# A change to a kernel

A Trainium2 kernel in Tile for eight cores. Each change is traced through the code before it is run; then its result is given, and at the end why.

## The inputs

From the reference program:

~~~python
kernel_name = 'mk_decoder_postln_d1_seqx_r4_370b8a'
~~~

The reference program's inputs, by name, type and shape, before any split over the cores:

~~~text
x: bfloat16 [2, 512, 1024]
ctx_4096: bfloat16 [2, 1024, 1024]
L0_attn_w_q: bfloat16 [1024, 4096]
L0_attn_w_k: bfloat16 [1024, 1024]
L0_attn_w_v: bfloat16 [1024, 1024]
L0_attn_w_o: bfloat16 [4096, 1024]
L0_attn_w_lq: bfloat16 [1024, 256]
L0_attn_w_lk: bfloat16 [256, 4096]
L0_attn_w_lv: bfloat16 [1024, 4096]
L0_attn_w_lo: bfloat16 [4096, 1024]
L0_xattn_x1_scale: bfloat16 [1]
L0_xattn_x1_zp: bfloat16 [1]
L0_xattn_x2_scale: bfloat16 [1]
L0_xattn_x2_zp: bfloat16 [1]
L0_ffn_weight: bfloat16 [1024, 1024]
~~~

## The kernel

This version passes the check below.

~~~python
import numpy as np
import ml_dtypes
import concourse.bass as bass
import concourse.tile as tile
from concourse import mybir
from concourse.libnrt import PhysicalAddress, get_dma_mask_from_physical, logical_to_physical_core_id
BF = mybir.dt.bfloat16
F32 = mybir.dt.float32
ALU = mybir.AluOpType
ACTF = mybir.ActivationFunctionType
AX = mybir.AxisListType
MAGIC = 12582912.0
GROUPS = [list(range(8))]
ALL = ("core_a", "core_b", "hbm")
def input_shard_spec():
    return {
        "ctx_4096": ("core_a", None, None),
        "L0_attn_w_q": (None, ALL),
        "L0_attn_w_k": (None, ALL),
        "L0_attn_w_v": (None, ALL),
        "L0_attn_w_o": (ALL, None),
        "L0_attn_w_lk": (None, ALL),
        "L0_attn_w_lv": (None, ALL),
        "L0_attn_w_lo": (ALL, None),
    }
def _constants():
    bf = ml_dtypes.bfloat16
    ident = np.eye(128, dtype=np.float32)
    i = np.arange(128)
    mask = np.zeros((128, 512), np.float32)
    mask[:, 384:] = np.where(i[None, :] > i[:, None], -1e30, 0.0)
    sel = np.zeros((128, 8, 128), np.float32)
    for r in range(8):
        for p in range(16):
            for tu in range(8):
                sel[r * 16 + p, tu, tu * 16 + p] = 1.0
    inv = 1.0 / 10000.0 ** (np.arange(0, 128, 2, dtype=np.float32) / 128.0)
    fr = np.outer(np.arange(512, dtype=np.float32), inv)
    emb = np.concatenate([fr, fr], -1).T
    cos = np.cos(emb)
    sin = np.sin(emb)
    sin[:64] *= -1.0
    sc = 1.0 / np.sqrt(128.0)
    sin = np.roll(sin, 64, 0)
    rope = np.stack([cos * sc, sin * sc, cos, sin], 1)
    cst = np.concatenate(
        [ident, mask, sel.reshape(128, 1024), rope.reshape(128, 2048)], 1
    )
    return cst.astype(np.float32).astype(bf)
def kernel(tc: tile.TileContext, ins: dict, outs: list) -> None:
    nc = tc.nc
    out = outs[0]
    x = ins["x"]
    cst_d = nc.inline_tensor(_constants(), name="cst")
    pid = nc.gpsimd.partition_id()
    import contextlib
    with contextlib.ExitStack() as st:
        cp = st.enter_context(tc.tile_pool(name="const", bufs=1))
        wk = st.enter_context(tc.tile_pool(name="work", bufs=2))
        ps = st.enter_context(tc.tile_pool(name="psum", bufs=2, space=bass.MemoryType.PSUM))
        def one(shape, name, dt=BF, tag=None):
            return cp.tile(shape, dt, name=name, tag=tag or name, bufs=1)
        cst = one([128, 640], "cst_sb")
        ident = cst[:, 0:128]
        mask = cst[:, 128:640]
        xs = [one([128, 1024], f"x0_{i}") for i in range(4)]
        warm = one([128, 512], "warm")
        nc.vector.memset(warm[:], 0.0)
        nc.scalar.dma_start(out=cst[:, 0:128], in_=cst_d[:, 0:128])
        for i in range(4):
            eng = nc.scalar if i == 2 else nc.sync
            eng.dma_start(out=xs[i][:], in_=x[0, i * 128 : (i + 1) * 128, :])
        wq = one([128, 8, 512], "wq")
        wqr = ins["L0_attn_w_q"].rearrange("(k p) n -> p k n", p=128)
        nc.scalar.dma_start(out=wq[:, :, 0:256], in_=wqr[:, :, 0:256])
        wkk = one([128, 8, 128], "wkk")
        nc.sync.dma_start(out=wkk[:], in_=ins["L0_attn_w_k"].rearrange("(k p) n -> p k n", p=128))
        xown = one([128, 1024], "xown")
        xv = x.rearrange("b (tu c p) d -> b c tu p d", c=4, p=16)
        nc.gpsimd.dma_start(
            out=xown[:],
            in_=xv[bass.ds(pid // 4, 1), bass.ds(pid % 4, 1), :, :, :].rearrange("b c tu p d -> (b c tu) p d"),
        )
        x1own = one([128, 512], "x1own")
        nc.gpsimd.dma_start(
            out=x1own[:],
            in_=x[1, :, :].rearrange("(i p) (g d) -> i g p d", p=128, g=2)[
                bass.ds(pid // 2, 1), bass.ds(pid % 2, 1), :, :
            ].rearrange("i g p d -> (i g p) d"),
        )
        wown = one([128, 1024], "wown")
        nc.gpsimd.dma_start(
            out=wown[:],
            in_=ins["L0_ffn_weight"].rearrange("(c p) n -> c p n", p=128)[bass.ds(pid, 1), :, :].rearrange(
                "c p n -> (c p) n"
            ),
        )
        nc.gpsimd.dma_start(out=cst[:, 128:640], in_=cst_d[:, 128:640])
        scl_b = one([128, 4], "sclb")
        for i, n in enumerate(["L0_xattn_x1_scale", "L0_xattn_x1_zp", "L0_xattn_x2_scale", "L0_xattn_x2_zp"]):
            nc.gpsimd.dma_start(out=scl_b[:, i : i + 1], in_=ins[n][:].partition_broadcast(128))
        rope = one([128, 4, 512], "rope")
        nc.scalar.dma_start(out=rope[:], in_=cst_d[:, 1664:3712].rearrange("p (a n) -> p a n", a=4))
        wlq = one([128, 8, 256], "wlq")
        nc.sync.dma_start(out=wlq[:], in_=ins["L0_attn_w_lq"].rearrange("(k p) n -> p k n", p=128))
        nc.sync.dma_start(out=wq[:, :, 256:512], in_=wqr[:, :, 256:512])
        wv = one([128, 8, 128], "wv")
        nc.sync.dma_start(out=wv[:], in_=ins["L0_attn_w_v"].rearrange("(k p) n -> p k n", p=128))
        wlv = [one([128, 4, 512], f"wlv{i}") for i in range(2)]
        wlvr = ins["L0_attn_w_lv"].rearrange("(k p) n -> p k n", p=128)
        for i in range(2):
            nc.sync.dma_start(out=wlv[i][:], in_=wlvr[:, 4 * i : 4 * i + 4, :])
        wlk = one([128, 2, 512], "wlk")
        nc.sync.dma_start(out=wlk[:], in_=ins["L0_attn_w_lk"].rearrange("(k p) n -> p k n", p=128))
        lqmine = one([128, 256], "lqmine")
        lqall = one([128, 8, 256], "lqall")
        wmine = one([128, 2], "wmine")
        wall = one([128, 8, 2], "wall")
        xT0 = one([128, 8, 512], "xT0")
        xT1mine = one([128, 4, 128], "xT1mine")
        xT1 = one([128, 4, 2, 4, 128], "xT1")
        qT = [one([128, 4, 512], f"qT{b}") for b in range(2)]
        kT = [one([128, 512], f"kT{b}") for b in range(2)]
        lkT = [one([128, 4, 512], f"lkT{b}") for b in range(2)]
        vv = [one([128, 4, 128], f"v{b}") for b in range(2)]
        lvv = [one([128, 4, 512], f"lv{b}") for b in range(2)]
        aT = [one([128, 8, 2, 2, 64], f"aT{t}") for t in range(4)]
        recv = [[one([128, 1024], f"rc{t}_{u}") for u in range(2)] for t in range(3)]
        pieces = [slice(0, 512), slice(512, 768), slice(768, 1024)]
        width = [512, 256, 256]
        recv3 = [one([128, 2 * w], f"rc3_{i}") for i, w in enumerate(width)]
        coll_scope = contextlib.ExitStack()
        coll = coll_scope.enter_context(
            tc.collective(
                replica_groups=GROUPS,
                shared_outs=[lqall[:], xT1[:], wall[:]] + [r[:] for rt in recv + [recv3] for r in rt],
                sems=12,
            )
        )
        sems = coll.sems
        def transpose_into(dst, src, split=False, hold=None, early=False):
            n = src.shape[-1] // 128
            if early:
                pt = ps.tile([128, 8, 128], BF, name="xp", tag="s", bufs=4)
            else:
                pt = ps.tile([128, 8, 128], BF, name="xp", tag="pp")
            for k in range(n):
                tp = nc.tensor.transpose(pt[:, k, :], src[:, k * 128 : (k + 1) * 128], ident)
                if k == 0 and hold:
                    after(tp, hold)
            d = n // 2 if split else n
            marks["xT"] = nc.vector.tensor_copy(out=dst[:, 0:d, :], in_=pt[:, 0:d, :])
            if split:
                nc.scalar.copy(out=dst[:, d:n, :], in_=pt[:, d:n, :])
        def xr(b, k):
            return xT0[:, k, :] if b == 0 else xT1[:, :, k // 4, k % 4, :]
        def xl(b, k, i):
            return xT0[:, k, i * 128 : (i + 1) * 128] if b == 0 else xT1[:, i, k // 4, k % 4, :]
        def keep_warm(n, lhsT, rhs, key=None):
            scr = ps.tile([128, 512], F32, name="scr", tag="pp")
            for i in range(n):
                mm = nc.tensor.matmul(scr[:], lhsT=lhsT, rhs=rhs, start=True, stop=True)
                if key:
                    after(mm, key)
        def mm_acc(o, pairs, hold=None):
            n = len(pairs)
            for i, (l, r) in enumerate(pairs):
                mm = nc.tensor.matmul(o, lhsT=l, rhs=r, start=i == 0, stop=i == n - 1)
                if i == 0 and hold:
                    after(mm, hold)
                marks["mm"] = mm
        marks = {}
        def after(inst, key):
            tc.add_manual_dep(
                inst.ins,
                marks[key].ins.name,
                mybir.DependencyInfo(mybir.DependencyClass.NoSync, mybir.DependencyReason.DATA),
                reason="spread side work",
            )
        def own_lq():
            xoT = one([128, 8, 128], "xoT")
            transpose_into(xoT[:], xown, hold="mm")
            for m in range(2):
                pp = ps.tile([128, 512], F32, name="pp", tag="pp")
                mm_acc(pp[:, 0:128], [(wlq[:, k, m * 128 : (m + 1) * 128], xoT[:, k, :]) for k in range(8)])
                nc.vector.tensor_copy(out=lqmine[:, m * 128 : (m + 1) * 128], in_=pp[:, 0:128])
            inc = coll.remote_dma_broadcast_einops(
                lqall[:], lqmine[:], remote_sem=sems[0], repeat="R p f -> S p R f"
            )
            marks["lq"] = coll.last_trigger
            coll.wait_inc(sems[0], inc, acquire=[lqall[:]])
        def own_wmax():
            for m in range(2):
                red = nc.vector.tensor_reduce(
                    out=wmine[:, m : m + 1], in_=wown[:, m * 512 : (m + 1) * 512],
                    axis=AX.X, op=ALU.max, apply_absolute_value=True,
                )
                after(red, "rope")
            inc = coll.remote_dma_broadcast_einops(
                wall[:], wmine[:], remote_sem=sems[10], repeat="R p f -> S p R f"
            )
            coll.wait_inc(sems[10], inc, acquire=[wall[:]])
        def rope_out(dst, pp, scaled, b, t1_engine=None):
            raw = wk.tile([128, 512], BF, name="raw", tag="raw", bufs=4)
            t1 = wk.tile([128, 512], BF, name="t1", tag="t1", bufs=3)
            t2 = wk.tile([128, 512], BF, name="t2", tag="t2", bufs=3)
            nc.scalar.copy(out=raw[:], in_=pp)
            c = 0 if scaled else 2
            (t1_engine or nc.gpsimd).tensor_mul(out=t1[:], in0=raw[:], in1=rope[:, c, :])
            if b == 0:
                for o, i in ((slice(0, 64), slice(64, 128)), (slice(64, 128), slice(0, 64))):
                    nc.vector.tensor_mul(out=t2[o, :], in0=raw[i, :], in1=rope[i, c + 1, :])
                sw = t2
            else:
                nc.vector.tensor_mul(out=t2[:], in0=raw[:], in1=rope[:, c + 1, :])
                sw = wk.tile([128, 512], BF, name="sw", tag="sw", bufs=3)
                nc.sync.dma_start(out=sw[0:64, :], in_=t2[64:128, :])
                marks["sw"] = nc.sync.dma_start(out=sw[64:128, :], in_=t2[0:64, :])
            marks["rope"] = nc.vector.tensor_add(out=dst, in0=t1[:], in1=sw[:])
        def transpose_x():
            keep_warm(6, warm[:, 0:128], warm[:])
            for i in range(4):
                transpose_into(xT0[:, :, i * 128 : (i + 1) * 128], xs[i], i == 3, None, True)
        def share_x1():
            transpose_into(xT1mine[:], x1own, hold="mm")
            inc = coll.remote_dma_broadcast_einops(
                xT1[:].rearrange("p i g k f -> p (i g) (k f)"), xT1mine[:].rearrange("p k f -> p (k f)"),
                remote_sem=sems[11], repeat="R p f -> S p R f",
            )
            marks["x1"] = coll.last_trigger
            coll.wait_inc(sems[11], inc, acquire=[xT1[:]])
        def proj_psum(b):
            if b == 0:
                return ps.tile([128, 512], F32, name="s", tag="s", bufs=4)
            return ps.tile([128, 512], F32, name="pp", tag="pp")
        def proj_k(b):
            pp = proj_psum(b)
            mm_acc(pp[:], [(wkk[:, k, :], xr(b, k)) for k in range(8)])
            rope_out(kT[b][:], pp[:], False, b)
        def proj_q(b, h):
            pp = proj_psum(b)
            mm_acc(pp[:], [(wq[:, k, h * 128 : (h + 1) * 128], xr(b, k)) for k in range(8)])
            rope_out(qT[b][:, h, :], pp[:], True, b)
        def proj_v(b):
            pv = ps.tile([128, 4, 128], F32, name="pp", tag="pp")
            for i in range(4):
                mm_acc(pv[:, i, :], [(xl(b, k, i), wv[:, k, :]) for k in range(8)])
            nc.scalar.copy(out=vv[b][:], in_=pv[:])
        def proj_lv(b, i, hold=None):
            pp = ps.tile([128, 512], F32, name="pp", tag="pp")
            mm_acc(pp[:], [(xl(b, k, i), wlv[k // 4][:, k % 4, :]) for k in range(8)], hold)
            nc.scalar.copy(out=lvv[b][:, i, :], in_=pp[:])
        def latent_k(b):
            lqv = lqall[:, 4 * b : 4 * b + 4, 0:256].rearrange("p c (m tu q) -> p m tu c q", m=2, tu=8)
            for h in range(4):
                pp = proj_psum(b)
                mm_acc(pp[:], [(wlk[:, m, h * 128 : (h + 1) * 128], lqv[:, m]) for m in range(2)])
                rope_out(lkT[b][:, h, :], pp[:], False, b, nc.vector if (b, h) == (0, 0) else None)
            marks["lk", b] = marks["mm"]
        def attention(b, t, hold=None):
            n = (t + 1) * 128
            for hp in range(2):
                pv = ps.tile([128, 2, 2, 128], F32, name="pv", tag="pv", bufs=1)
                for hh in range(2):
                    h = hp * 2 + hh
                    s = [ps.tile([128, 512], F32, name="s", tag="s", bufs=4) for y in range(2)]
                    qt = qT[b][:, h, t * 128 : (t + 1) * 128]
                    for y in range(2):
                        kk = kT[b][:, 0:n] if y == 0 else lkT[b][:, h, 0:n]
                        marks["pe", b, t, h] = nc.tensor.matmul(s[y][:, 0:n], lhsT=qt, rhs=kk, start=True, stop=True)
                        if hold:
                            after(marks["pe", b, t, h], hold)
                    nm = wk.tile([128, 2], F32, name="nm", tag="nm", bufs=4)
                    sn = wk.tile([128, 2, 512], F32, name="sn", tag="sn", bufs=3)
                    for y in range(2):
                        nc.vector.tensor_tensor_reduce(
                            out=sn[:, y, 0:n], in0=s[y][:, 0:n], in1=mask[:, 512 - n : 512], scale=-1.0,
                            scalar=3.0e38, op0=ALU.add, op1=ALU.min, accum_out=nm[:, y : y + 1],
                        )
                    p = wk.tile([128, 2, 512], BF, name="p", tag="p", bufs=3)
                    sm = wk.tile([128, 2], F32, name="sm", tag="sm", bufs=4)
                    rs = wk.tile([128, 2], F32, name="rs", tag="rs", bufs=4)
                    for y in range(2):
                        marks["act", b, t, h] = nc.scalar.activation(
                            out=p[:, y, 0:n], in_=sn[:, y, 0:n], func=ACTF.Exp,
                            bias=nm[:, y : y + 1], scale=-1.0, accum_out=sm[:, y : y + 1],
                        )
                    nc.vector.reciprocal(out=rs[:], in_=sm[:])
                    marks["pool"] = nc.gpsimd.tensor_scalar(
                        out=p[:, 0, 0:n], in0=p[:, 0, 0:n], scalar1=rs[:, 0:1], scalar2=0.0, op0=ALU.mult, op1=ALU.add
                    )
                    nc.vector.tensor_scalar(
                        out=p[:, 1, 0:n], in0=p[:, 1, 0:n], scalar1=rs[:, 1:2], scalar2=None, op0=ALU.mult
                    )
                    pt = ps.tile([128, 2, 512], BF, name="tp", tag="pt", bufs=1)
                    for y in range(2):
                        for j in range(t + 1):
                            nc.tensor.transpose(
                                pt[:, y, j * 128 : (j + 1) * 128], p[:, y, j * 128 : (j + 1) * 128], ident
                            )
                    pts = wk.tile([128, 2, 512], BF, name="pts", tag="pts", bufs=3)
                    marks["dve", b, t, h] = nc.vector.tensor_copy(out=pts[:, :, 0:n], in_=pt[:, :, 0:n])
                    for y in range(2):
                        mm_acc(
                            pv[:, y, hh, :],
                            [
                                (
                                    vv[b][:, j, :] if y == 0 else lvv[b][:, j, h * 128 : (h + 1) * 128],
                                    pts[:, y, j * 128 : (j + 1) * 128],
                                )
                                for j in range(t + 1)
                            ],
                        )
                for y in range(2):
                    nc.scalar.copy(
                        out=aT[t][:, 4 * y + 2 * hp : 4 * y + 2 * hp + 2, :, b, :],
                        in_=pv[:, y].rearrange("p h (u q) -> p h u q", u=2),
                    )
        held = []
        def oproj(t, hold={}):
            for u in range(2):
                os_ = wk.tile([128, 1024], BF, name="os", tag="os", bufs=3)
                for nh in range(2):
                    pp = ps.tile([128, 512], F32, name="pp", tag="pp")
                    for k in range(8):
                        mm = nc.tensor.matmul(
                            pp[:], lhsT=aT[t][:, k, u].rearrange("p b q -> p (b q)"),
                            rhs=wo[:, k, nh * 512 : (nh + 1) * 512], start=k == 0, stop=k == 7,
                        )
                        if k == 0 and (u, nh) in hold:
                            held.append((mm, hold[u, nh]))
                    nc.scalar.copy(out=os_[:, nh * 512 : (nh + 1) * 512], in_=pp[:])
                sem = sems[1 + 2 * t + u]
                inc = coll.remote_dma_broadcast_einops(
                    recv[t][u][:], os_[:], remote_sem=sem, rearrange="R (S p) n -> S (R p) n"
                )
                coll.wait_inc(sem, inc, acquire=[recv[t][u][:]])
        def oproj_last():
            for i, w in enumerate(width):
                os_ = wk.tile([128, 1024], BF, name="os", tag="os", bufs=3)
                for u in range(2):
                    pp = ps.tile([128, 512], F32, name="pp", tag="pp")
                    mm_acc(
                        pp[:, 0:w],
                        [(aT[3][:, k, u].rearrange("p b q -> p (b q)"), wo[:, k, pieces[i]]) for k in range(8)],
                    )
                    dst = os_[:, u * w : (u + 1) * w]
                    if u == 1 and i > 1:
                        nc.vector.tensor_copy(out=dst, in_=pp[:, 0:w])
                    else:
                        nc.scalar.copy(out=dst, in_=pp[:, 0:w])
                inc = coll.remote_dma_broadcast_einops(
                    recv3[i][:], os_[:, 0 : 2 * w], remote_sem=sems[7 + i], rearrange="R (S p) n -> S (R p) n"
                )
                coll.wait_inc(sems[7 + i], inc, acquire=[recv3[i][:]])
            return os_
        transpose_x()
        proj_q(0, 0)
        proj_q(0, 1)
        proj_k(0)
        own_lq()
        proj_q(0, 2)
        share_x1()
        proj_q(0, 3)
        wo = one([128, 8, 1024], "wo")
        for i, n in enumerate(["L0_attn_w_o", "L0_attn_w_lo"]):
            wr = ins[n].rearrange("(k p) n -> p k n", p=128)
            for j in range(2):
                ld = nc.gpsimd.dma_start(out=wo[:, 4 * i + 2 * j : 4 * i + 2 * j + 2, :], in_=wr[:, 2 * j : 2 * j + 2, :])
                after(ld, "x1")
        sel = one([128, 8, 128], "sel")
        ld = nc.gpsimd.dma_start(out=sel[:], in_=cst_d[:, 640:1664].rearrange("p (a m) -> p a m", a=8))
        after(ld, "x1")
        proj_v(0)
        latent_k(0)
        proj_lv(0, 0)
        proj_lv(0, 1, ("lk", 0))
        proj_k(1)
        marks["k1"] = marks["mm"]
        attention(0, 0, "k1")
        own_wmax()
        proj_lv(0, 2)
        attention(0, 1)
        latent_k(1)
        proj_q(1, 0)
        proj_q(1, 1)
        attention(0, 2)
        proj_lv(0, 3)
        proj_q(1, 2)
        proj_q(1, 3)
        attention(0, 3)
        proj_v(1)
        proj_lv(1, 0)
        attention(1, 0)
        ctx = [one([128, 4, 1024], "ctx0", tag="xT0"), one([128, 4, 1024], "ctx1", tag="wq")]
        cr = ins["ctx_4096"][0].rearrange("(k p) n -> p k n", p=128)
        for k in range(8):
            marks["ld"] = nc.sync.dma_start(out=ctx[k // 4][:, k % 4, :], in_=cr[:, k, :])
            after(marks["ld"], "sw")
        wfr = ins["L0_ffn_weight"].rearrange("(k p) n -> p k n", p=128)
        wfp = [one([128, 2, 1024], f"wf{i}", tag=tg) for i, tg in enumerate(["lkT0", "lv0", "qT0", "rope"])]
        wfk = [wfp[k // 2][:, k % 2, :] for k in range(8)]
        for k in range(8):
            marks["ld"] = nc.sync.dma_start(out=wfk[k], in_=wfr[:, k, :])
            after(marks["ld"], "sw")
        scl = one([128, 4], "scl", F32, tag="lqmine")
        nc.vector.tensor_copy(out=scl[:], in_=scl_b[:])
        rcs = one([128, 2], "rcs", F32)
        nc.vector.reciprocal(out=rcs[:, 0:1], in_=scl[:, 0:1])
        nc.vector.reciprocal(out=rcs[:, 1:2], in_=scl[:, 2:3])
        s12 = one([128, 1], "s12", F32)
        nc.vector.tensor_mul(out=s12[:], in0=scl[:, 0:1], in1=scl[:, 2:3])
        ncs = one([128, 1], "ncs", F32)
        nc.vector.tensor_scalar(out=ncs[:], in0=rcs[:, 0:1], scalar1=-1.0, scalar2=None, op0=ALU.mult)
        ns12 = one([128, 1], "ns12", F32)
        nc.vector.tensor_scalar(out=ns12[:], in0=s12[:], scalar1=-1.0, scalar2=None, op0=ALU.mult)
        nz2 = one([128, 1], "nz2", F32)
        nc.vector.tensor_scalar(out=nz2[:], in0=scl[:, 3:4], scalar1=-1.0, scalar2=None, op0=ALU.mult)
        rsum = one([128, 8], "rsum", F32)
        def quant_ctx(k, key):
            ck = ctx[k // 4][:, k % 4, :]
            a = wk.tile([128, 1024], F32, name="qa", tag="qa", bufs=2)
            first = nc.scalar.activation(out=a[:], in_=ck, func=ACTF.Relu, scale=rcs[:, 1:2], bias=scl[:, 3:4])
            after(first, key)
            nc.vector.tensor_scalar(out=a[:], in0=a[:], scalar1=255.0, scalar2=MAGIC, op0=ALU.min, op1=ALU.add)
            nc.gpsimd.tensor_scalar(out=a[:], in0=a[:], scalar1=1.0, scalar2=-MAGIC, op0=ALU.mult, op1=ALU.add)
            nc.vector.tensor_scalar(
                out=ck, in0=a[:], scalar1=nz2[:, 0:1], scalar2=0.0, op0=ALU.add, op1=ALU.add,
                accum_out=rsum[:, k : k + 1],
            )
        q2 = ctx
        gath = {
            r: one([128, 1024], f"gath{r}", tag=g)
            for r, g in zip(range(1, 8), ["x0_2", "x0_3", "xoT", "wkk", "wv", "wlk", "wown"])
        }
        wm = one([128, 1], "wm", F32)
        nc.vector.tensor_reduce(out=wm[:], in_=wall[:], axis=AX.XY, op=ALU.max)
        proj_lv(1, 1)
        proj_lv(1, 2)
        identf = one([128, 128], "identf", F32)
        nc.gpsimd.tensor_copy(out=identf[:], in_=ident)
        onesr = one([1, 128], "onesr", F32)
        nc.gpsimd.memset(onesr[:], 1.0)
        pw = ps.tile([128, 512], F32, name="pp", tag="pp")
        nc.tensor.transpose(pw[0:1, 0:128], wm[:], identf[:])
        wm1 = one([1, 1], "wm1", F32)
        nc.vector.tensor_reduce(out=wm1[:], in_=pw[0:1, 0:128], axis=AX.X, op=ALU.max)
        attention(1, 1)
        pw2 = ps.tile([128, 512], F32, name="pp", tag="pp")
        nc.tensor.matmul(pw2[:, 0:1], lhsT=onesr[:], rhs=wm1[:], start=True, stop=True)
        ws = one([128, 2], "ws", F32)
        nc.vector.tensor_scalar(out=ws[:, 1:2], in0=pw2[:, 0:1], scalar1=1e-12, scalar2=1.0 / 448.0, op0=ALU.max, op1=ALU.mult)
        nc.vector.reciprocal(out=ws[:, 0:1], in_=ws[:, 1:2])
        oproj(0)
        for g in gath.values():
            after(nc.gpsimd.memset(g[:], 0.0), "pool")
        yT = [one([128, 4, 128], f"yT{i}", tag=f"x0_{i}") for i in range(2)]
        for i in range(2):
            after(nc.gpsimd.memset(yT[i][:, :, 96:128], 0.0), "pool")
        quant_ctx(0, ("act", 1, 1, 1))
        quant_ctx(1, ("act", 1, 1, 3))
        attention(1, 2)
        quant_ctx(2, ("act", 1, 2, 1))
        quant_ctx(3, ("act", 1, 2, 3))
        oproj(1, {(0, 1): ("pe", 1, 2, 3), (1, 0): ("pe", 1, 3, 0), (1, 1): ("pe", 1, 3, 1)})
        proj_lv(1, 3)
        attention(1, 3)
        for mm, key in held:
            after(mm, key)
        for k in range(4, 8):
            quant_ctx(k, ("act", 1, 3, 3))
        for w in wfp:
            sc_ = nc.vector.tensor_scalar(
                out=w[:], in0=w[:], scalar1=ws[:, 0:1], scalar2=448.0, op0=ALU.mult, op1=ALU.min
            )
            after(sc_, ("dve", 1, 3, 3))
            nc.vector.tensor_scalar(out=w[:], in0=w[:], scalar1=-448.0, scalar2=None, op0=ALU.max)
        rmean = one([128, 2, 8], "rmean", F32)
        rm3 = one([128, 8, 3], "rm3")
        nc.vector.tensor_scalar(out=rmean[:, 0, :], in0=rsum[:], scalar1=1.0 / 1024.0, scalar2=None, op0=ALU.mult)
        for i in range(3):
            nc.vector.tensor_copy(out=rm3[:, :, i], in_=rmean[:, i % 2, :])
            if i < 2:
                nc.vector.tensor_sub(out=rmean[:, 1 - i % 2, :], in0=rmean[:, i % 2, :], in1=rm3[:, :, i])
        oproj(2)
        y = [ps.tile([128, 512], F32, name="s", tag="s", bufs=4)[:, 0:w] for w in width]
        os_last = oproj_last()
        marks["last"] = marks["mm"]
        for half, tag in enumerate(["pv", "pt"]):
            yp = ps.tile([128, 4, 96], F32, name="yp", tag=tag, bufs=1)
            for c in range(4):
                for j in range(6):
                    mm = nc.tensor.matmul(
                        yp[:, c, j * 16 : (j + 1) * 16],
                        lhsT=recv[j // 2][j % 2][:, (4 * half + c) * 128 : (4 * half + c + 1) * 128],
                        rhs=sel[:, 0, 0:16], start=True, stop=True,
                    )
                    after(mm, "last")
            copy = nc.vector.tensor_copy if half else nc.scalar.copy
            copy(out=yT[half][:, :, 0:96], in_=yp[:])
        marks["yp"] = mm
        for i, (dst, cols) in enumerate(zip(y, pieces)):
            after(nc.tensor.matmul(dst, lhsT=ident, rhs=xown[:, cols], start=True, stop=False), "yp")
            for k in range(width[i] // 128):
                c = cols.start // 128 + k
                mm = nc.tensor.matmul(
                    dst[:, k * 128 : (k + 1) * 128], lhsT=yT[c // 4][:, c % 4, :], rhs=ident, start=False, stop=False
                )
                after(mm, ("sel", i - 1) if i else "yp")
            for u in range(2):
                w = width[i]
                marks["sel", i] = nc.tensor.matmul(
                    dst, lhsT=sel[:, 6 + u, :], rhs=recv3[i][:, u * w : (u + 1) * w], start=False, stop=u == 1
                )
        eps = one([128, 1], "eps", F32)
        nc.gpsimd.memset(eps[:], 1e-5)
        def power(out_, var, p):
            func = ACTF.Abs_reciprocal_sqrt if p < 0 else ACTF.Sqrt
            nc.scalar.activation(out=out_, in_=var, func=func, bias=eps[:], scale=1.0)
        def small(name, n=1):
            return one([128, n], name, F32)
        quarter = [slice(q * 256, (q + 1) * 256) for q in range(4)]
        def transposed(dst, src, q, tag, **ops):
            pt = ps.tile([128, 2, 128], BF, name="tp", tag=tag, bufs=2 if tag == "pp" else 1)
            for k in range(2):
                marks["tp"] = nc.tensor.transpose(pt[:, k, :], src[:, k * 128 : (k + 1) * 128], ident)
            nc.vector.tensor_scalar(out=dst, in0=pt[:], **ops)
        def product(lhsT, rhs, order=range(8), mean=None):
            if mean is not None:
                mm_acc(mean, [(lhsT[:, k, :], rm3[:, k, :]) for k in order])
            o = []
            for q in range(4):
                if mean is None or q == 0:
                    t_ = ps.tile([128, 512], F32, name="s", tag="s", bufs=4)
                elif q == 1:
                    t_ = ps.tile([128, 512], F32, name="pp", tag="pp")
                else:
                    t_ = ps.tile([128, 512], F32, name="pq", tag=["pt", "pv"][q - 2], bufs=1)
                o.append(t_[:, 0:256])
                mm_acc(o[q], [(lhsT[:, k, :], rhs[k][:, quarter[q]]) for k in order], "tp" if q else None)
            return o
        last = recv3[2]
        st1 = small("st1", 24)[:].rearrange("p (q s) -> p q s", q=4)
        for i, w in enumerate(width):
            dst = y[i]
            for q in range(w // 256):
                nc.vector.bn_stats(out=st1[:, pieces[i].start // 256 + q, :], in_=dst[:, q * 256 : (q + 1) * 256])
        keep_warm(9, ident, last[:])
        mv1, mv3 = small("mv1", 2), small("mv3", 2)
        nc.vector.bn_aggr(out=mv1[:], in_=st1)
        r1 = small("r1", 7)
        rq = small("rq", 3)
        power(r1[:, 0:1], mv1[:, 1:2], -0.5)
        nc.vector.tensor_mul(out=rq[:, 2:3], in0=mv1[:, 0:1], in1=ncs[:])
        nc.vector.tensor_mul(out=rq[:, 0:1], in0=r1[:, 0:1], in1=rcs[:, 0:1])
        nc.vector.scalar_tensor_tensor(
            out=rq[:, 1:2], in0=rq[:, 2:3], scalar=r1[:, 0:1], in1=scl[:, 1:2], op0=ALU.mult, op1=ALU.add
        )
        yq = [y[0][:, 0:256], y[0][:, 256:512], y[1], y[2]]
        q1T = one([128, 8, 128], "q1T", tag="rc1_0")
        turn = [0, 1, 3, 2]
        qfs = [
            one([128, 256], f"qf{q}", F32, tag=f"rc2_{q // 2}" if q % 2 else "rc1_1" if q == 0 else "rc0_1")
            for q in range(4)
        ]
        for q in turn:
            if q == 3:
                nc.vector.tensor_scalar(
                    out=qfs[q][:], in0=yq[q], scalar1=rq[:, 0:1], scalar2=rq[:, 1:2], op0=ALU.mult, op1=ALU.add
                )
                nc.vector.tensor_scalar(
                    out=qfs[q][:], in0=qfs[q][:], scalar1=0.0, scalar2=None, op0=ALU.max
                )
            else:
                nc.scalar.activation(out=qfs[q][:], in_=yq[q], func=ACTF.Relu, scale=rq[:, 0:1], bias=rq[:, 1:2])
        for i, q in enumerate(turn):
            qb = wk.tile([128, 256], BF, name="qb", tag="qb", bufs=4)
            nc.vector.tensor_scalar(
                out=qb[:], in0=qfs[q][:], scalar1=MAGIC, scalar2=MAGIC, op0=ALU.add, op1=ALU.subtract
            )
            transposed(
                q1T[:, 2 * q : 2 * q + 2, :], qb, q, ["pt", "pv"][i % 2],
                scalar1=255.0, scalar2=scl[:, 1:2], op0=ALU.min, op1=ALU.subtract,
            )
        nc.vector.scalar_tensor_tensor(
            out=r1[:, 1:2], in0=mv1[:, 0:1], scalar=-1.0, in1=r1[:, 0:1], op0=ALU.mult, op1=ALU.mult
        )
        pm = ps.tile([128, 512], F32, name="pp", tag="pp")
        yb = product(q1T, [q2[k // 4][:, k % 4, :] for k in range(8)], [0, 1, 2, 3, 6, 7, 4, 5], pm[:, 0:3])
        keep_warm(7, q1T[:, 7, :], q2[1][:, 3, 0:512], "mm")
        nc.vector.tensor_scalar(
            out=r1[:, 4:7], in0=pm[:, 0:3], scalar1=ns12[:, 0:1], scalar2=r1[:, 1:2],
            op0=ALU.mult, op1=ALU.add, accum_out=r1[:, 3:4],
        )
        x1 = one([128, 1024], "x1f", F32, tag="wlq")
        for q in range(4):
            nc.scalar.activation(
                out=x1[:, quarter[q]], in_=yq[q], func=ACTF.Identity, scale=r1[:, 0:1], bias=r1[:, 3:4]
            )
        y2 = one([128, 1024], "y2", F32, tag="wlv0")
        sq = small("sq", 5)
        junk = one([128, 1024], "junk", tag="x0_0")
        ext = small("ext", 5)
        nc.gpsimd.memset(ext[:, 4:5], 1e-12 * 1e-5**0.5)
        for q in range(4):
            c = quarter[q]
            nc.vector.scalar_tensor_tensor(
                out=y2[:, c], in0=yb[q], scalar=s12[:, 0:1], in1=x1[:, c], op0=ALU.mult, op1=ALU.add
            )
            nc.vector.tensor_reduce(
                out=ext[:, q : q + 1], in_=y2[:, c], axis=AX.X, op=ALU.max, apply_absolute_value=True
            )
            nc.scalar.activation(out=junk[:, c], in_=y2[:, c], func=ACTF.Square, accum_out=sq[:, q : q + 1])
        r2 = small("r2", 6)
        nc.vector.tensor_reduce(out=r2[:, 2:3], in_=ext[:], axis=AX.X, op=ALU.max)
        nc.vector.reciprocal(out=r2[:, 3:4], in_=r2[:, 2:3])
        xqT = one([128, 8, 128], "xqT", tag="rc0_0")
        xqs = []
        for q in range(4):
            xq = wk.tile([128, 256], BF, name="qb", tag="qb", bufs=4)
            src = y2[:, q * 256 : (q + 1) * 256]
            if q % 2 == 0:
                marks["xq_dve"] = nc.vector.tensor_scalar(
                    out=xq[:], in0=src, scalar1=r2[:, 3:4], scalar2=None, op0=ALU.mult
                )
            else:
                marks["xq_act"] = nc.scalar.activation(out=xq[:], in_=src, func=ACTF.Copy, scale=r2[:, 3:4])
            xqs.append(xq)
        for q in range(4):
            transposed(
                xqT[:, 2 * q : 2 * q + 2, :], xqs[q], q, ["pt", "pv", "pp", "pp"][q], scalar1=1.0, scalar2=-1.0, op0=ALU.min, op1=ALU.max
            )
        sqr = nc.vector.tensor_reduce(out=sq[:, 4:5], in_=sq[:, 0:4], axis=AX.X, op=ALU.add)
        after(sqr, "xq_dve")
        sqt = nc.scalar.activation(
            out=r2[:, 1:2], in_=sq[:, 4:5], func=ACTF.Abs_reciprocal_sqrt, bias=eps[:], scale=1.0 / 1024.0
        )
        after(sqt, "xq_act")
        fs = small("fs", 2)
        nc.vector.tensor_mul(out=fs[:, 0:1], in0=r2[:, 1:2], in1=ws[:, 1:2])
        nc.vector.tensor_mul(out=fs[:, 1:2], in0=fs[:, 0:1], in1=r2[:, 2:3])
        x2 = one([128, 1024], "x2f", F32, tag="wlv1")
        for j in range(2):
            c = slice(j * 512, (j + 1) * 512)
            nc.scalar.activation(out=x2[:, c], in_=y2[:, c], func=ACTF.Copy, scale=r2[:, 1:2])
        yc = product(xqT, wfk)
        y3 = one([128, 1024], "y3", F32, tag="lqall")
        st3 = small("st3", 24)[:].rearrange("p (q s) -> p q s", q=4)
        for q in range(4):
            c = quarter[q]
            nc.vector.scalar_tensor_tensor(
                out=y3[:, c], in0=yc[q], scalar=fs[:, 1:2], in1=x2[:, c], op0=ALU.mult, op1=ALU.add
            )
            nc.vector.bn_stats(out=st3[:, q, :], in_=y3[:, c])
        nc.vector.bn_aggr(out=mv3[:], in_=st3)
        r3 = small("r3", 2)
        power(r3[:, 0:1], mv3[:, 1:2], -0.5)
        nc.vector.scalar_tensor_tensor(
            out=r3[:, 1:2], in0=mv3[:, 0:1], scalar=-1.0, in1=r3[:, 0:1], op0=ALU.mult, op1=ALU.mult
        )
        fin = one([128, 1024], "fin", tag="x0_1")
        nc.scalar.activation(
            out=fin[:, 768:1024], in_=y3[:, 768:1024], func=ACTF.Identity, scale=r3[:, 0:1], bias=r3[:, 1:2]
        )
        nc.vector.tensor_scalar(
            out=fin[:, 0:768], in0=y3[:, 0:768], scalar1=mv3[:, 0:1], scalar2=r3[:, 0:1],
            op0=ALU.subtract, op1=ALU.mult,
        )
        coll_scope.close()
        with tc.collective(replica_groups=GROUPS, shared_outs=[g[:] for g in gath.values()], sems=7) as c2:
            for arm in tc.SwitchCoreId([mybir.EngineType.Pool]):
                rank = arm.logical % 8
                chip = [
                    logical_to_physical_core_id(arm.logical - rank + r, arm.node_id_4, trn_type="TRN2")
                    for r in range(8)
                ]
                masks = [get_dma_mask_from_physical(c, chip[0]) for c in chip]
                pa = PhysicalAddress.from_phys(chip[0], node_id=arm.node_id_4)
                if rank > 0:
                    c2.remote_dma(
                        gath[rank][:], fin[:], remote_sem=c2.sems[rank - 1],
                        pid=pa.pnc, routing_id=pa.rid, dma_engine_mask=masks[rank],
                    )
                else:
                    c2.wait_entry_barrier(synchronizes=[g[:] for g in gath.values()])
                    for r in range(1, 8):
                        c2.wait_inc(c2.sems[r - 1], bin(masks[r]).count("1"), acquire=[gath[r][:]])
        ov = out.rearrange("b (tu c p) d -> b c tu p d", c=4, p=16)
        for r in range(8):
            src = fin[:] if r == 0 else gath[r][:]
            eng = nc.scalar if r % 2 else nc.sync
            eng.dma_start(out=ov[r // 4, r % 4], in_=src)
~~~

## The check

Each version is built for the chip and then run in the instruction-level simulator with its race detector on. The run must end, and the outputs must be finite and agree with the reference within bounds. A version can fail by a data race, a semaphore race, a deadlock, NaN or inf, wrong values, a read of memory that it has not written, or a refusal by the build. The simulator fills memory that was never written with NaN and refuses most reads of bytes that still belong to an earlier tile. Tile gives a tile its slot at its first write; tiles of one tag take their slots in the order in which the code first writes them, while other ready work may be reordered; a deadlock over slots is found when the kernel is built. The race detector takes semaphore waits and drains, with what follows from them, as order. Queue order serves between TensorE's matmuls and transposes, except in the row-tile case below; on another engine it does not order a compute instruction's write after an earlier compute instruction's read, whatever the distance. It also counts as data races, when nothing orders them, two engines on one PSUM bank and 32-partition quadrant, reads included; two matmuls from different row tiles of one tiling mode into one bank and quadrant; and two Pool instructions in which different Q7 cores both read or both write the same 16 partitions, the cores being counted from each operand's start partition. A wait on an engine's compute instruction covers its earlier compute instructions. Most reads of SBUF or PSUM bytes last written under another tensor's name are refused, padding included.

## Change 1, to the kernel above

~~~diff
--- before.py
+++ after.py
@@ -408,12 +408,13 @@
         rcs = one([128, 2], "rcs", F32)
         nc.vector.reciprocal(out=rcs[:, 0:1], in_=scl[:, 0:1])
         nc.vector.reciprocal(out=rcs[:, 1:2], in_=scl[:, 2:3])
-        s12 = one([128, 1], "s12", F32)
-        nc.vector.tensor_mul(out=s12[:], in0=scl[:, 0:1], in1=scl[:, 2:3])
+        rs12 = one([128, 2], "rs12", F32)
+        nc.vector.tensor_mul(out=rs12[:, 0:1], in0=rcs[:, 0:1], in1=rcs[:, 1:2])
+        nc.vector.tensor_scalar(
+            out=rs12[:, 1:2], in0=rs12[:, 0:1], scalar1=rs12[:, 0:1], scalar2=1e-5, op0=ALU.mult, op1=ALU.mult
+        )
         ncs = one([128, 1], "ncs", F32)
         nc.vector.tensor_scalar(out=ncs[:], in0=rcs[:, 0:1], scalar1=-1.0, scalar2=None, op0=ALU.mult)
-        ns12 = one([128, 1], "ns12", F32)
-        nc.vector.tensor_scalar(out=ns12[:], in0=s12[:], scalar1=-1.0, scalar2=None, op0=ALU.mult)
         nz2 = one([128, 1], "nz2", F32)
         nc.vector.tensor_scalar(out=nz2[:], in0=scl[:, 3:4], scalar1=-1.0, scalar2=None, op0=ALU.mult)
         rsum = one([128, 8], "rsum", F32)
@@ -582,34 +583,46 @@
                 q1T[:, 2 * q : 2 * q + 2, :], qb, q, ["pt", "pv"][i % 2],
                 scalar1=255.0, scalar2=scl[:, 1:2], op0=ALU.min, op1=ALU.subtract,
             )
+        nc.vector.tensor_mul(out=r1[:, 2:3], in0=r1[:, 0:1], in1=rs12[:, 0:1])
         nc.vector.scalar_tensor_tensor(
-            out=r1[:, 1:2], in0=mv1[:, 0:1], scalar=-1.0, in1=r1[:, 0:1], op0=ALU.mult, op1=ALU.mult
+            out=r1[:, 1:2], in0=mv1[:, 0:1], scalar=-1.0, in1=r1[:, 2:3], op0=ALU.mult, op1=ALU.mult
         )
         pm = ps.tile([128, 512], F32, name="pp", tag="pp")
         yb = product(q1T, [q2[k // 4][:, k % 4, :] for k in range(8)], [0, 1, 2, 3, 6, 7, 4, 5], pm[:, 0:3])
         keep_warm(7, q1T[:, 7, :], q2[1][:, 3, 0:512], "mm")
         nc.vector.tensor_scalar(
-            out=r1[:, 4:7], in0=pm[:, 0:3], scalar1=ns12[:, 0:1], scalar2=r1[:, 1:2],
+            out=r1[:, 4:7], in0=pm[:, 0:3], scalar1=-1.0, scalar2=r1[:, 1:2],
             op0=ALU.mult, op1=ALU.add, accum_out=r1[:, 3:4],
         )
         x1 = one([128, 1024], "x1f", F32, tag="wlq")
         for q in range(4):
             nc.scalar.activation(
-                out=x1[:, quarter[q]], in_=yq[q], func=ACTF.Identity, scale=r1[:, 0:1], bias=r1[:, 3:4]
+                out=x1[:, quarter[q]], in_=yq[q], func=ACTF.Identity, scale=r1[:, 2:3], bias=r1[:, 3:4]
             )
         y2 = one([128, 1024], "y2", F32, tag="wlv0")
         sq = small("sq", 5)
         junk = one([128, 1024], "junk", tag="x0_0")
-        ext = small("ext", 5)
-        nc.gpsimd.memset(ext[:, 4:5], 1e-12 * 1e-5**0.5)
+        ext = small("ext", 8)
+        low = one([128, 256], "low", F32, tag="rc0_1")
+        nc.gpsimd.tensor_scalar(
+            out=ext[:, 4:5], in0=rs12[:, 0:1], scalar1=1e-12 * 1e-5**0.5, scalar2=0.0, op0=ALU.mult, op1=ALU.add
+        )
         for q in range(4):
             c = quarter[q]
-            nc.vector.scalar_tensor_tensor(
-                out=y2[:, c], in0=yb[q], scalar=s12[:, 0:1], in1=x1[:, c], op0=ALU.mult, op1=ALU.add
-            )
-            nc.vector.tensor_reduce(
-                out=ext[:, q : q + 1], in_=y2[:, c], axis=AX.X, op=ALU.max, apply_absolute_value=True
-            )
+            nc.vector.tensor_tensor_reduce(
+                out=y2[:, c], in0=yb[q], in1=x1[:, c], scale=1.0, scalar=0.0,
+                op0=ALU.add, op1=ALU.max, accum_out=ext[:, q : q + 1],
+            )
+            if q >= 2:
+                nc.vector.tensor_reduce(
+                    out=ext[:, 3 + q : 4 + q], in_=y2[:, c], axis=AX.X, op=ALU.max, apply_absolute_value=True
+                )
+            elif q == 1:
+                nc.gpsimd.tensor_tensor(out=low[:], in0=y2[:, quarter[0]], in1=y2[:, c], op=ALU.min)
+            if q == 2:
+                nc.vector.tensor_reduce(
+                    out=ext[:, 7:8], in_=low[:], axis=AX.X, op=ALU.max, apply_absolute_value=True
+                )
             nc.scalar.activation(out=junk[:, c], in_=y2[:, c], func=ACTF.Square, accum_out=sq[:, q : q + 1])
         r2 = small("r2", 6)
         nc.vector.tensor_reduce(out=r2[:, 2:3], in_=ext[:], axis=AX.X, op=ALU.max)
@@ -633,7 +646,7 @@
         sqr = nc.vector.tensor_reduce(out=sq[:, 4:5], in_=sq[:, 0:4], axis=AX.X, op=ALU.add)
         after(sqr, "xq_dve")
         sqt = nc.scalar.activation(
-            out=r2[:, 1:2], in_=sq[:, 4:5], func=ACTF.Abs_reciprocal_sqrt, bias=eps[:], scale=1.0 / 1024.0
+            out=r2[:, 1:2], in_=sq[:, 4:5], func=ACTF.Abs_reciprocal_sqrt, bias=rs12[:, 1:2], scale=1.0 / 1024.0
         )
         after(sqt, "xq_act")
         fs = small("fs", 2)
~~~

### Trace

1. The hunks, in order:
 - Setup: `s12` and `ns12` go. `rs12` [128,2] F32 arrives, with column 0 = `rcs0*rcs1` and column 1 = column 0 squared times 1e-5.
 - Before the first product: `r1[:, 2:3]` = `r1[:, 0:1]*rs12[:, 0:1]`, and `r1[:, 1:2]` now uses it.
 - The correction on `pm`: `scalar1` becomes -1.0.
 - `x1` takes scale `r1[:, 2:3]`.
 - `ext` grows to 8 columns, a new `low` uses tag `rc0_1`, and column 4 is written by a Pool `tensor_scalar`.
 - The `y2` loop: `tensor_tensor_reduce` with `accum_out`, a Pool min, and fewer reductions.
 - `sqt`: the bias becomes `rs12[:, 1:2]`.

2. Setup. `rcs` columns 0 and 1 are written by two reciprocals before `rs12` is formed. Column 1 reads column 0 as both `in0` and `scalar1`. The Trainium skill's Vector page warns that a [P,1] result used as the next instruction's scalar is read stale without a semaphore. Here both instructions name the same tile, and Tile generates the wait from that tracked read after write. `scalar1` is a pointer and `scalar2` an immediate, a form `rq` and `quant_ctx` also take. Each column has a writer.

3. Do any reads of the removed names survive? `s12` was read by `ns12` and by the old `y2` line; `ns12` was read by the old `pm` line. The diff replaces all three. `eps` remains read in `power`, so it is still written and used. No dangling name is left.

4. The algebra of the first part. Write S = s1*s2. The old value was y2 = S*yb + rstd*(y-mean) - S*sum(pm). The new `r1[2]` = rstd/S and `r1[1]` = -mean*rstd/S. The `pm` instruction has `op0=mult`, `op1=add` and `accum_out`. Does the accumulator add `r1[1]` once or three times over the three columns? The old formula needs it once to give the LayerNorm shift, so with an accumulator `scalar2` is the starting value and `op1` the reduction. `quant_ctx` agrees with 0.0 and add. The new result is `r1[3]` = -mean*rstd/S - sum(pm). Then `x1` = (y-mean)*rstd/S - sum(pm), and `yb + x1` = y2/S. `r1[:, 2:3]` was an unused column of seven, written now before `r1[1]` and `x1` read it.

5. The algebra after it. `sq` sums (y2/S)^2. `sqt` = 1/sqrt(mean/S^2 + 1e-5/S^2) = S/sqrt(mean+1e-5) for positive S. `x2` = (y2/S)*that, which is the old value. `xq` = y2/absmax is unchanged by scaling. `fs[1]` = `r2[1]`*`ws`*absmax/S, so S cancels there as well. The floor in `ext[4]` is multiplied by 1/S, which matches. The identity asks for S > 0. The drawn scale values are left out; they are quantisation scales, so a positive sign is the reading of the printed names, and a negative S would turn the sign of `x2`.

6. The loop, q=0. `tensor_tensor_reduce` reads `yb[0]` from PSUM (tag `s`) and `x1` columns 0:256 from SBUF, writes `y2` columns 0:256 and `ext[0]`. One tensor input lies in PSUM, which the PSUM page allows. Is `scalar=0.0` with max a clamp on `y2` itself, turning negative values to zero? In attention the same instruction has `scalar=3.0e38` and min, and its `accum_out` serves as the row minimum of the negated scores, used as the softmax bias. 3e38 is the neutral start for min. That fits a reduction start value, as the tensor_scalar accumulator in step 4 does. A clamp at 3e38 would be invisible there, so attention alone does not exclude it; the parallel with `pm` favours the start value. On that reading `ext[0]` = max(0, max y2) and `y2` keeps its sign.

7. q=1: the same instruction reads `yb[1]` (tag `pp`) and writes `ext[1]`, then Pool writes `low` = min(y2 quarter 0, y2 quarter 1). q=2: `ext[2]`, then the absolute maximum into `ext[5]`, then that of `low` into `ext[7]`. q=3: `ext[3]` and `ext[6]`. With `ext[4]`, indices 0 to 7 are all written before `r2[2]` reads all eight.

8. Does `low` lose an extreme? For a pair (a,b)=(-5,3), min=-5 gives 5. For (4,2), min=2 while `ext` 0 or 1 holds 4. For (-1,-7), min=-7 gives 7. Every negative extreme is the min of its pair, every positive one is in the accumulators, and a positive min never exceeds them. Together with quarters 2 and 3 this is the exact absolute maximum.

9. The slot of `low`. Tag `rc0_1` held `recv[0][1]` (2048 bytes per partition), then `qfs[2]`, since q=2 is even and not 0. `low` is 256*4 = 1024 bytes and becomes the third user. Its first write comes after `qfs[2]`, whose last reader is the `qb` instruction of q=2. That feeds `q1T`, then `yb`, then `y2`, then `low`, so no wait circle arises. All 1024 bytes are written under the name `low` before the Vector reduction reads them.

10. Pool legality and order. All operands of the new Pool instructions are in SBUF: `rs12`, `ext`, `y2`, `low`. The two start at partition 0 over 128 partitions, so each Q7 core stays on its own sixteen. `ext[4]` uses mult then add 0.0, the form the softmax line uses on Pool. Min in a Pool `tensor_tensor` has no other use in the code; the skill lists elementwise arithmetic there and names no exclusion of min. Some build risk stays.

11. Other engines. `ACTF.Square` and Pool both only read `y2`, which is never rewritten. `ext` columns from Pool and Vector are disjoint, and the final reduction depends on both under the tile. PSUM: `yb` banks are read by Vector only, after the matmuls, as dependencies require; `y` banks are read by Scalar for `x1`. The `pp` rotation is `pm`, `yb[1]`, then the scratch of `keep_warm`, which waits for the reader of `pm`. That reader now needs `r1[1]`, hence `r1[2]` and `rs12`, none of which comes from TensorE after the scratch. No cycle.

12. `sqt` takes a [128,1] F32 bias pointer as before, now from `rs12[:, 1:2]`, written long before. With scales near 0.05, 1/S is about 400 and the bias about 1.6, well inside fp32.

13. Weighing. No race, missing writer or slot circle was found, and the rescaling cancels in both uses. The riskiest new access is the reuse of tag `rc0_1` by `low`, closed by the chain from the `qb` read of `qfs[2]` through `product` to `y2`. What remains is the meaning of `scalar=0.0` with max, the sign of S, and min on Pool. The forecast is a pass.

Verdict before the run: it passes the check (chance of passing: 80 in 100).

### Result

The version was refused by the build.

~~~text
AssertionError: tensor_tensor on nc.gpsimd: min with in0 dt.float32, in1 dt.float32 and out dt.float32 has no Pool-engine datapath: with a floating-point out the Pool engine runs only pow, or add, subtract and mult on floating-point inputs (neuron-cc: NCC_IBIR766 "the Pool engine only supports pow/add/subtract/mult for float TensorTensor", or NCC_IXCG966 / NCC_IXCG083 when in0 is a 32- or 64-bit integer); use nc.vector.tensor_tensor
~~~

## Trying a fix

The build refuses a `tensor_tensor` on `nc.gpsimd` whose op is min and whose `in0`, `in1` and `out` are all float32. With a floating-point out, Pool runs only pow, or add, subtract and mult. The one line with that shape is the one the change adds at q == 1: `low` is F32 and both inputs are quarters of `y2`, also F32. Step 10 listed min on Pool as a build risk but did not find it illegal. The other new Pool instruction, into `ext[:, 4:5]`, is a `tensor_scalar` with mult and add, as in `attention` and `quant_ctx`. A repair can supply the same pairwise minimum on an engine that has it. The message names `nc.vector.tensor_tensor`. Only the engine moves, so the rescaling, the accumulated maxima and the shared reduction of `low` stay.

~~~diff
--- before.py
+++ after.py
@@ -619,5 +619,5 @@
                 )
             elif q == 1:
-                nc.gpsimd.tensor_tensor(out=low[:], in0=y2[:, quarter[0]], in1=y2[:, c], op=ALU.min)
+                nc.vector.tensor_tensor(out=low[:], in0=y2[:, quarter[0]], in1=y2[:, c], op=ALU.min)
             if q == 2:
                 nc.vector.tensor_reduce(
~~~

Vector accepts min on float32, and both inputs start at partition 0 in SBUF. `low` keeps its 1024 bytes in the 2048-byte slot of `rc0_1`, after the last read of `qfs[2]`; its writer and reader are now both on Vector, with Tile's wait between them. No count changes. What the refusal may have hidden is the meaning of `scalar=0.0` as a start value, the sign of the scales, or an accumulator rule. These look sound, so a pass is likely. Chance of passing: 87 in 100.

The patched version passed the check.

The run confirms that the Pool min was the fault and that the rest of the change agrees with the reference; the patched version was not run on a chip. The patch cures the fault without adding order for its own sake. It gives up running that min on Pool beside Vector's work: Vector now forms `low` as well as reducing it. The code shows no other place to mend.

## Why change 1 failed

The deciding rule is the message's: on floating-point data, Pool's two-tensor instruction has only the operations pow, add, subtract and mult. Before the change no Pool line needed another: `rope_out` gives Pool a `tensor_mul`, and `own_wmax` and the `y2` loop took their maxima with `nc.vector.tensor_reduce`.

The trace in hindsight. Step 10 went wrong. It says "Min in a Pool `tensor_tensor` has no other use in the code; the skill lists elementwise arithmetic there and names no exclusion of min", and goes on with "Some build risk stays". The absence of an exclusion was taken as support, although the operation had no precedent on that engine.

The printed code gave a hint, not proof: every Pool computation of the passing kernel uses mult, add, a copy or a memset, while each min and max stands on `nc.vector`. `quant_ctx` even gives `op0=ALU.min` to Vector and only the following mult and add to Pool. Step 13 named min on Pool as a remaining doubt but ranked the tag reuse of `low` as the riskiest access.

Step 6 settled the meaning of `scalar=0.0` with max by a parallel only. The patched version keeps that instruction and agrees with the reference, which fits a start value and not a clamp on `y2`. The deciding steps 4, 5, 8 and 9 on the rescaling, the extremes and the slot agree with that run too. Step 2 is wrong in one detail that decides nothing: the `tensor_scalar` that uses `rq` takes pointers for both scalars, so only `quant_ctx` of the two names given there shows a pointer with an immediate.

To carry over. When a change puts a floating-point two-tensor operation on Pool, check the operation itself against what Pool runs: by the message, only pow, add, subtract and mult are accepted there, so a min belongs on Vector.
